# Token attention, then six layers of windowed attention with gated feed-forward

A Trainium2 kernel in Tile, and a series of changes to it. Each change is traced through the code, then its result is given.

The kernel first runs a small-head attention over 8 units of two batch rows, software-pipelined by `merge`, and leaves the normalised, transposed result in the resident tiles `xg`. It then makes one pass per tile over 6 layers of 32 tiles: `stage_p` projects q, k and v on the tensor engine, queued transposes line up q, k and the probabilities, `stage_s` forms masked scores and exponentials, `stage_v` applies them to v, and `stage_w` adds the output projection back into `xg`. `stage_f` runs the gated feed-forward on two batch rows at a time (the last two rows of the last layer singly) and, in the last layer, writes the output. Each stage except `stage_x` is a generator, and `merge` interleaves their steps by the key `(c + off) / n`, which fixes the code order. Rotating SBUF slots and eight PSUM banks split over pools carry the data; dependency tracking over that code order supplies the semaphores.

## The inputs

The reference program's inputs, by name, type and shape:

~~~text
L0_attn_x: float32 [16, 256, 128]
L0_attn_W_qkv: float32 [128, 384]
L0_attn_ln_gamma: float32 [8]
L0_attn_ln_beta: float32 [8]
L0_attn_W_proj: float32 [128, 128]
L0_attn_b_proj: float32 [128]
L0_ffn_Wqkv: float32 [6, 128, 3072]
L0_ffn_q_scale: float32 [6, 64]
L0_ffn_k_scale: float32 [6, 64]
L0_ffn_Wo: float32 [6, 1024, 128]
L0_ffn_ln_g: float32 [6, 128]
L0_ffn_ln_b: float32 [6, 128]
L0_ffn_W1: float32 [6, 128, 682]
L0_ffn_b1: float32 [6, 682]
L0_ffn_W2: float32 [6, 341, 128]
L0_ffn_b2: float32 [6, 128]
~~~

## The kernel

This version passes the check below.

~~~python
from contextlib import ExitStack
import numpy as np
import concourse.bass as bass
import concourse.tile as tile
from concourse import mybir
from concourse.masks import make_identity
from concourse._compat import with_exitstack
F32 = mybir.dt.float32
FR = mybir.dt.float32r
HP = mybir.dt.float16
BF = mybir.dt.bfloat16
AF = mybir.ActivationFunctionType
ALU = mybir.AluOpType
AX = mybir.AxisListType
PSUM = bass.MemoryType.PSUM
DEPTH = 6
LAYERS = 6
WB = 2
NV = 4
NSUM = 8
LAG_S, LAG_P, LAG_V, LAG_W = 1, 2, 3, 4
OFF_S, OFF_V, OFF_W, OFF_F = 1.1, 0.16, 0.9, 0.0
LOAD_AT = 9
LASTG = 1
TAIL = True
SPLIT = (2, 3, 2, 1)
SPLIT0 = (2, 2, 2, 1, 1)
USE = dict(p=0, t=1, v=1, s=2, w=3, f=3)
LQ0, LH0, LS0, LO0, LN0 = 2, 4, 6, 7, 9
F0 = (0.3, 0.3, 0.6, 0.4, 0.6, 0.3)
NB = 16
NG = 4
GB = 4
H = 16
EPS = 1e-5
CHUNKS = ((0, 128), (128, 128), (256, 85))
QPRE = 2.0
KPRE = 4.0
MASK = 1e30
VPRE = 16.0
WOPRE = 64.0
WPRE = 64.0
@with_exitstack
def kernel_body(
    ctx: ExitStack,
    tc: tile.TileContext,
    x_in,
    w0,
    g0,
    be0,
    wp0,
    bp0,
    wqkv,
    qsc,
    ksc,
    wo,
    lng,
    lnb,
    w1,
    b1,
    w2,
    b2,
    tabs,
    masks,
    out,
):
    nc = tc.nc
    V, S, G, T = nc.vector, nc.scalar, nc.gpsimd, nc.tensor
    dma = nc.sync.dma_start
    const = ctx.enter_context(tc.tile_pool(name="const", bufs=1))
    dpool = ctx.enter_context(tc.tile_pool(name="dram", bufs=1, space=bass.MemoryType.DRAM))
    ident = const.tile([128, 128], F32, name="ident")
    make_identity(nc, ident)
    onesm = const.tile([128, 128], F32, name="onesm")
    G.memset(onesm, 1.0 / 128.0)
    center = const.tile([128, 128], F32, name="center")
    V.tensor_tensor(center, ident, onesm, ALU.subtract)
    epst = const.tile([128, 1], F32, name="epst")
    G.memset(epst, EPS)
    tiny = const.tile([128, 1], F32, name="tiny")
    G.memset(tiny, 1e-36)
    xg = [const.tile([128, GB, 257], F32, name=f"xg{g}") for g in range(NG)]
    for g in range(NG):
        G.memset(xg[g][64:128, :, 0:1], 0.0)
    r1d = [dpool.tile([128, 8, 128], F32, name=f"r1d{g}") for g in range(NG)]
    wpool = ctx.enter_context(tc.tile_pool(name="wpool", bufs=1))
    w2t = wpool.tile([128, 3, 128], F32, name="w2t")
    G.memset(w2t, 0.0)
    b1t = wpool.tile([128, 2, 3], F32, name="b1t")
    G.memset(b1t, 0.0)
    w1hl = wpool.tile([128, 2, 2, 384], FR, name="w1hl")
    wohl = wpool.tile([128, 2, 8, 128], HP, name="wohl")
    b2t = wpool.tile([128, 1], F32, name="b2t")
    wq = [wpool.tile([128, 2, 512], HP, name=f"wqkv{n}") for n in range(6)]
    tqs = {}
    def load_qkv(i, n):
        raw = wpool.tile([128, 512], F32, name="wraw", bufs=2)
        dma(raw, wqkv[i][:, n * 512 : n * 512 + 512])
        S.activation(wq[n][:, 0], raw, AF.Copy, scale=WPRE)
        V.scalar_tensor_tensor(wq[n][:, 1], raw, WPRE, wq[n][:, 0], ALU.mult, ALU.subtract)
    def load_tq(i):
        tq = wpool.tile([128, 2, 2, 2, 2, 32], F32, name="tq", bufs=2)
        raw = wpool.tile([128, 512], F32, name="wraw", bufs=2)
        tab = raw.rearrange("p (s j f g d) -> p s j f g d", s=2, j=2, f=2, g=2)
        dma(tab, tabs)
        raw = wpool.tile([128, 512], F32, name="wraw", bufs=2)
        for s, src in ((0, qsc), (1, ksc)):
            rep = raw[:, s * 64 : s * 64 + 64]
            dma(rep, src[i].partition_broadcast(128))
            for pt in range(2):
                V.tensor_tensor(
                    tq[:, s, pt],
                    tab[:, s, pt],
                    rep.rearrange("p (f o d) -> p f o d", f=2, o=1).to_broadcast([128, 2, 2, 32]),
                    ALU.mult,
                )
        tqs[i] = tq
    def load_wo(i):
        for hb in range(2):
            rawf = wpool.tile([128, 4, 128], F32, name="wraw", bufs=2)
            dma(rawf, wo[i][:, hb * 4 : hb * 4 + 4])
            S.activation(wohl[:, 0, hb * 4 : hb * 4 + 4], rawf, AF.Copy, scale=WOPRE)
            V.scalar_tensor_tensor(
                wohl[:, 1, hb * 4 : hb * 4 + 4], rawf, WOPRE, wohl[:, 0, hb * 4 : hb * 4 + 4], ALU.mult, ALU.subtract
            )
    def column(dst, src):
        dma(dst, src.rearrange("(f o) -> f o", o=1))
    def load_w1(i, bank):
        gb = wpool.tile([128, 2], F32, name="gb", bufs=1)
        column(gb[:, 0:1], lng[i])
        column(gb[:, 1:2], lnb[i])
        for t in range(2):
            raw = wpool.tile([128, 512], F32, name="wraw", bufs=2)
            G.memset(raw[:, 341:384], 0.0)
            dma(raw[:, 0:341], w1[i][:, t * 341 : t * 341 + 341])
            for n, (a, k) in enumerate(CHUNKS):
                column(b1t[0:k, t, n : n + 1], b1[i][t * 341 + a : t * 341 + a + k])
            pm = bank()
            for n in range(3):
                T.matmul(
                    pm[:, n : n + 1], raw[:, n * 128 : n * 128 + 128], gb[:, 1:2], start=(n == 0), stop=(n == 2)
                )
            V.tensor_tensor(b1t[:, t], b1t[:, t], pm[:, 0:3], ALU.add)
            V.tensor_scalar(raw[:, 0:384], raw[:, 0:384], gb[:, 0:1], None, ALU.mult)
            pm = bank()
            T.matmul(pm[:, 0:384], center, raw[:, 0:384], start=True, stop=True)
            S.copy(raw[:, 0:384], pm[:, 0:384])
            V.tensor_copy(w1hl[:, 0, t], raw[:, 0:384])
            G.tensor_tensor(w1hl[:, 1, t], raw[:, 0:384], w1hl[:, 0, t].bitcast(F32), ALU.subtract)
    def load_w2(i):
        for n, (a, k) in enumerate(CHUNKS):
            dma(w2t[0:k, n], w2[i][a : a + k])
        column(b2t, b2[i])
    S.preload_act_table_set("natural_log_exp_and_others")
    def merge(parts):
        todo = []
        for off, n, gen in parts:
            for c in range(n):
                todo.append(((c + off) / n, len(todo), gen))
        for _, _, gen in sorted(todo, key=lambda e: e[:2]):
            next(gen, None)
    def first_attention(p1, p2, p3, pqp, psp0, pop, pyp, ptp=None):
        ptp = ptp or pyp
        def rsqrt(dst, src, scale):
            if dst.shape[1] != 128:
                S.activation(dst, src, AF.Ln, bias=epst, scale=scale)
                S.activation(dst, dst, AF.Exp, scale=-0.5)
                return
            n = dst.shape[1]
            a = p3.tile([128, n], F32, name=f"rqa{n}")
            b = p3.tile([128, n], F32, name=f"rqb{n}")
            V.tensor_scalar(b, src, scale, EPS, ALU.mult, ALU.add)
            S.activation(a, b, AF.Ln)
            S.activation(a, a, AF.Exp, scale=-0.5)
            V.tensor_tensor(b, b, a, ALU.mult)
            V.tensor_tensor(b, b, a, ALU.mult)
            V.tensor_scalar(b, b, -0.5, 1.5, ALU.mult, ALU.add)
            V.tensor_tensor(dst, b, a, ALU.mult)
        def row_stats(xt, pre):
            mu = p3.tile([128, 4], F32, name=f"{pre}mu")
            rs = p3.tile([128, 4], F32, name=f"{pre}rs")
            sq = p3.tile([128, 128], F32, name="sq0")
            for t in range(4):
                S.activation(sq, xt[:, t], AF.Copy, scale=-1.0 / 128.0, accum_out=mu[:, t : t + 1])
            for t in range(4):
                S.activation(sq, xt[:, t], AF.Square, bias=mu[:, t : t + 1], accum_out=rs[:, t : t + 1])
            rsqrt(rs, rs, 1.0 / 128.0)
            return mu, rs
        U = {}
        class Unit:
            pass
        def load_x(u):
            e = U[u] = Unit()
            e.xt = p3.tile([128, 4, 128], F32, name="xt", bufs=5)
            dma(e.xt, x_in[2 * u : 2 * u + 2].rearrange("b (j t) c -> t (b j) c", j=2))
        w0r = p1.tile([128, 384], F32, name="w0r", bufs=1)
        load_x(0)
        dma(w0r, w0)
        wp = p3.tile([128, 2, 128], F32, name="wp", bufs=1)
        for c in range(2):
            dma(wp[c * 64 : c * 64 + 64], wp0)
        gam = p1.tile([128, 8], F32, name="gam", bufs=1)
        bet = p1.tile([128, 8], F32, name="bet", bufs=1)
        bpt = p3.tile([128, 128], F32, name="bpt", bufs=1)
        dma(gam, g0.partition_broadcast(128))
        dma(bet, be0.partition_broadcast(128))
        dma(bpt, bp0.partition_broadcast(128))
        pm = pqp.tile([128, 512], F32, name="pq")
        T.matmul(pm[:, 0:384], onesm, w0r, start=True, stop=True)
        V.tensor_tensor(w0r, w0r, pm[:, 0:384], ALU.subtract)
        w3 = w0r[:, 0:256].rearrange("p (h d) -> p h d", d=8)
        wm = p1.tile([128, 32], F32, name="wm", bufs=1)
        V.tensor_reduce(wm, w3, AX.X, ALU.add)
        V.tensor_scalar(wm, wm, 0.125, None, ALU.mult)
        V.tensor_tensor(w3, w3, wm.unsqueeze(2).to_broadcast([128, 32, 8]), ALU.subtract)
        w0hl = p1.tile([128, 2, 384], FR, name="w0hl", bufs=1)
        V.tensor_copy(w0hl[:, 0], w0r)
        V.tensor_tensor(w0hl[:, 1], w0r, w0hl[:, 0].bitcast(F32), ALU.subtract)
        NV0 = 12
        v0 = [p3.tile([128, 2, 8, 18], HP, name=f"v0_{t}", bufs=1) for t in range(NV0)]
        for t in range(NV0):
            G.memset(v0[t][:, 0, :, 16:18], 1.0)
            G.memset(v0[t][:, 1, :, 16:18], 0.0)
        def stage_load(u):
            if u:
                load_x(u)
            e = U[u]
            _, e.rs = row_stats(e.xt, "a")
            e.rv = p1.tile([128, 4], F32, name="rv")
            V.tensor_scalar(e.rv, e.rs, VPRE, None, ALU.mult)
            yield
            e.xnt = p1.tile([128, 2, 4, 128], FR, name="xnt")
            pt = ptp.tile([128, 4, 128], F32, name="pt" if ptp is not pyp else "py")
            for t in range(4):
                T.transpose(pt[:, t], e.xt[:, t], ident)
            S.copy(e.xnt[:, 0], pt)
            V.tensor_tensor(e.xnt[:, 1], pt, e.xnt[:, 0].bitcast(F32), ALU.subtract)
            G.tensor_tensor(e.xt, e.xt, bpt.unsqueeze(1).to_broadcast([128, 4, 128]), ALU.add)
            yield
        def stage_qkv(u):
            e = U[u]
            e.qk = p1.tile([128, 4, 256], F32, name="qk")
            for t in range(4):
                pq = pqp.tile([128, 512], F32, name="pq")
                for n, (a, b) in enumerate(((0, 0), (0, 1), (1, 0))):
                    T.matmul(pq[:, 0:384], e.xnt[:, a, t], w0hl[:, b], start=(n == 0), stop=(n == 2))
                S.activation(e.qk[:, t], pq[:, 0:256], AF.Copy, scale=e.rs[:, t : t + 1])
                v = v0[(4 * u + t) % NV0]
                pv = pq[:, 256:384].rearrange("p (m e) -> p m e", m=8)
                rv = e.rv[:, t : t + 1]
                S.activation(v[:, 0, :, 0:16], pv, AF.Copy, scale=rv)
                V.scalar_tensor_tensor(v[:, 1, :, 0:16], pv, rv, v[:, 0, :, 0:16], ALU.mult, ALU.subtract)
                yield
            qk3 = e.qk.rearrange("p t (h d) -> p (t h) d", d=8)
            sq = p1.tile([128, 128, 8], F32, name="sqk")
            S.activation(sq, qk3, AF.Square)
            sm = p1.tile([128, 128], F32, name="sm")
            V.tensor_reduce(sm, sq, AX.X, ALU.add)
            rsqrt(sm, sm, 0.125)
            V.tensor_tensor(qk3, qk3, sm.unsqueeze(2).to_broadcast([128, 128, 8]), ALU.mult)
            G.tensor_tensor(qk3, qk3, gam.unsqueeze(1).to_broadcast([128, 128, 8]), ALU.mult)
            G.tensor_tensor(qk3, qk3, bet.unsqueeze(1).to_broadcast([128, 128, 8]), ALU.add)
            yield
        def stage_heads(u):
            e = U[u]
            e.hl = []
            for s in range(2):
                src = e.qk[:, :, s * 128 : s * 128 + 128].rearrange("p t (h d) -> p t h d", d=8)
                hl = p1.tile([128, 4, 16, 4, 8], HP, name=f"hl{s}")
                for t in range(4):
                    hi, lo = hl[:, t, :, 0], hl[:, t, :, 2 if s else 1]
                    S.copy(hi, src[:, t])
                    G.tensor_tensor(lo, src[:, t], hi, ALU.subtract)
                    if s:
                        V.tensor_copy(hl[:, t, :, 1:4:2], hl[:, t, :, 0:3:2])
                    else:
                        V.tensor_copy(hl[:, t, :, 2:4], hl[:, t, :, 0:2])
                tr = p2.tile([128, 4, 4, 128], HP, name=f"tr{s}")
                nc.sync.dma_start_transpose(
                    tr.rearrange("p t i q -> p (t i) q"), hl.rearrange("p t h a d -> p (t h a d)")
                )
                e.hl.append(tr)
                yield
        def stage_soft(u, n2):
            e = U[u]
            p0 = p2.tile([128, 2, 8, 128], F32, name="p0")
            for n in range(2):
                t = 2 * n2 + n
                for jj in range(2):
                    ps = psp0.tile([128, 4, 2, 64], F32, name="ps")
                    for i in range(4):
                        for c in range(2):
                            cols = slice(64 * c, 64 * c + 64)
                            for vp in range(2):
                                r = slice(64 * jj + 32 * vp, 64 * jj + 32 * vp + 32)
                                T.matmul(
                                    ps[64 * vp : 64 * vp + 64, i, c],
                                    e.hl[0][r, t, i, cols],
                                    e.hl[1][r, t, i, cols],
                                    start=True,
                                    stop=True,
                                )
                    nm = p2.tile([128, 8], F32, name="nm0", bufs=4)
                    psf = ps.rearrange("p i c k -> p (i c) k")
                    V.tensor_reduce(nm, psf, AX.X, ALU.max)
                    V.tensor_tensor(
                        p0[:, n, 4 * jj : 4 * jj + 4].rearrange("p i (c k) -> p (i c) k", c=2),
                        psf,
                        nm.unsqueeze(2).to_broadcast([128, 8, 64]),
                        ALU.subtract,
                    )
                    yield
            e.pt = {}
            for n in range(2):
                pf = p0[:, n]
                S.activation(pf, pf, AF.Exp)
                ph = p2.tile([128, 2, 8, 128], HP, name="ph")
                S.copy(ph[:, 0], pf)
                G.tensor_tensor(ph[:, 1], pf, ph[:, 0], ALU.subtract)
                e.pt[n] = p3.tile([128, 16, 128], HP, name="pt0", bufs=3)
                nc.sync.dma_start_transpose(e.pt[n], ph.rearrange("p l m k -> p (l m k)"))
                yield
        def stage_out(u, n2):
            e = U[u]
            for n in range(2):
                t = 2 * n2 + n
                pt0 = e.pt[n]
                v = v0[(4 * u + t) % NV0]
                o0 = p3.tile([128, 2, 8, 8], F32, name="o0")
                for c in range(2):
                    r = slice(64 * c, 64 * c + 64)
                    po = pop.tile([128, 8, 18], F32, name="po")
                    for gm in range(8):
                        p = gm % 4 * 2 + gm // 4
                        for q, (a, b) in enumerate(((0, 0), (0, 1), (1, 0))):
                            T.matmul(po[:, p], pt0[r, a * 8 + gm], v[r, b, p], start=(q == 0), stop=(q == 2))
                    rc = p3.tile([128, 8], F32, name="rc0")
                    V.reciprocal(rc, po[:, :, 16])
                    for hp in range(2):
                        h = slice(64 * hp, 64 * hp + 64)
                        V.tensor_tensor(
                            o0[h, c],
                            po[h, :, hp * 8 : hp * 8 + 8],
                            rc[h].unsqueeze(2).to_broadcast([64, 8, 8]),
                            ALU.mult,
                        )
                yield
                py = pyp.tile([128, 512], F32, name="py")
                T.transpose(py[:, 0:128], o0.rearrange("p c a b -> p (c a b)"), ident)
                ot0 = p3.tile([128, 128], F32, name="ot0")
                S.copy(ot0, py[:, 0:128])
                py = pyp.tile([128, 512], F32, name="py")
                for c in range(2):
                    r = slice(64 * c, 64 * c + 64)
                    for hp in range(2):
                        T.matmul(
                            py[r, 0:128],
                            ot0[r, hp * 64 : hp * 64 + 64],
                            wp[r, hp],
                            start=(hp == 0),
                            stop=(hp == 1),
                        )
                V.scalar_tensor_tensor(e.xt[:, t], py[:, 0:128], 1.0 / VPRE, e.xt[:, t], ALU.mult, ALU.add)
                yield
        def stage_norm(u):
            e = U[u]
            g, hb = divmod(u, 2)
            dma(r1d[g][:, 4 * hb : 4 * hb + 4], e.xt)
            mu, rs = row_stats(e.xt, "b")
            xn = p3.tile([128, 4, 128], F32, name="xn")
            V.tensor_tensor(mu, mu, rs, ALU.mult)
            for t in range(4):
                S.activation(xn[:, t], e.xt[:, t], AF.Identity, bias=mu[:, t : t + 1], scale=rs[:, t : t + 1])
            yield
            pt = ptp.tile([128, 4, 128], F32, name="pt" if ptp is not pyp else "py")
            for t in range(4):
                T.transpose(pt[:, t], xn[:, t], ident)
            pb = pt.rearrange("p (b j) t -> p b (j t)", j=2)
            S.copy(xg[g][0:64, 2 * hb : 2 * hb + 2, 0:256], pb[0:64])
            S.copy(xg[g][64:128, 2 * hb : 2 * hb + 2, 1:257], pb[64:128])
            yield
        NU = 8
        for k in range(2 * NU + LN0):
            parts = []
            for lag, step, off, n, stage in (
                (0, 2, F0[0], 2, stage_load),
                (LH0, 2, F0[1], 2, stage_heads),
                (LQ0, 2, F0[2], 5, stage_qkv),
                (LS0, 1, F0[3], 6, stage_soft),
                (LO0, 1, F0[4], 4, stage_out),
                (LN0, 2, F0[5], 2, stage_norm),
            ):
                m, n2 = divmod(k - lag, 2)
                if 0 <= m < NU and (step == 1 or n2 == 0):
                    parts.append((off, n, stage(m, n2) if step == 1 else stage(m)))
            merge(parts)
            if LAYERS and LOAD_AT < k < LOAD_AT + 7:
                load_qkv(0, k - LOAD_AT - 1)
            if LAYERS and k == LOAD_AT + 7:
                load_tq(0)
                load_wo(0)
                load_w1(0, lambda: pqp.tile([128, 512], F32, name="pq"))
                load_w2(0)
    def layernorm_half(sq, dst, src, bank):
        pm = bank()
        n = src.shape[1]
        T.matmul(pm.rearrange("p (b t) -> p b t", b=n), center, src, start=True, stop=True)
        S.activation(sq, pm, AF.Square)
        pm = bank()
        T.matmul(pm, onesm, sq, start=True, stop=True)
        S.activation(sq, pm, AF.Ln, bias=epst)
        S.activation(sq, sq, AF.Exp, scale=-0.5)
        V.tensor_tensor(
            dst.rearrange("p (b t) -> p b t", b=n), src, sq.rearrange("p (b t) -> p b t", b=n), ALU.mult
        )
    with ExitStack() as st:
        fas = [st.enter_context(tc.tile_pool(name=f"fa{n}", bufs=2)) for n in range(3)]
        fps = [
            st.enter_context(tc.tile_pool(name=f"fp{n}", bufs=k, space=PSUM)) for n, k in enumerate(SPLIT0)
        ]
        first_attention(*fas, *fps)
    banks = [ctx.enter_context(tc.tile_pool(name=f"bank{n}", bufs=k, space=PSUM)) for n, k in enumerate(SPLIT)]
    def bank(kind):
        n = USE[kind]
        return banks[n].tile([128, 512], F32, name=f"bank{n}")
    front = ctx.enter_context(tc.tile_pool(name="front", bufs=WB))
    keep = ctx.enter_context(tc.tile_pool(name="keep", bufs=1))
    work = ctx.enter_context(tc.tile_pool(name="work", bufs=WB))
    identr = keep.tile([128, 128], FR, name="identr")
    V.tensor_copy(identr, ident)
    identb = keep.tile([128, 128], BF, name="identb")
    V.tensor_copy(identb, ident)
    maskf = keep.tile([128, 2, 64], F32, name="maskf")
    dma(maskf, masks)
    maskb = keep.tile([128, 2, 64], BF, name="maskb")
    V.tensor_copy(maskb, maskf)
    vbs = [keep.tile([128, 2, 8, 65], F32, name=f"vb{n}") for n in range(NV)]
    for n in range(NV):
        G.memset(vbs[n][:, :, :, 64:65], WPRE / VPRE)
    vw0 = [keep.tile([128, 8, 65], F32, name=f"vw0_{n}") for n in range(4)]
    for n in (0, 2):
        G.memset(vw0[n], 0.0)
    tiles = {}
    total = LAYERS * 32
    class Tl:
        pass
    def stage_x(t):
        i, r = divmod(t, 32)
        g, r = divmod(r, 8)
        b, j = divmod(r, 2)
        d = tiles[t] = Tl()
        d.t, d.i, d.g, d.b, d.j = t, i, g, b, j
        if j == 0:
            xhl = front.tile([128, 2, 2, 4, 32], HP, name="xhl", bufs=2)
            xb = xg[g][:, b, 0:256].rearrange("p (j w t) -> p j w t", j=2, w=4)[:, :, ::-1]
            S.copy(xhl[:, 0], xb)
            G.tensor_tensor(xhl[:, 1], xb, xhl[:, 0], ALU.subtract)
            d.xhl = xhl.rearrange("p a j s t -> p a j (s t)")
        else:
            d.xhl = tiles[t - 1].xhl
    turns = []
    def turn(k):
        for f in turns[:k]:
            f()
        del turns[:k]
    def turned(src, dst, mb):
        hold = []
        def one(m):
            if m == 0:
                hold.append(bank("t").rearrange("p (m q) -> p m q", q=128))
            tc.keep_in_program_order(T.transpose(hold[0][:, m], src[:, m], ident))
            if m == 3:
                S.copy(dst[:, mb * 4 : mb * 4 + 4], hold[0])
        turns.extend((lambda m=m: one(m)) for m in range(4))
    def project(d, n):
        pp = bank("p")
        for q, (a, c) in enumerate(((0, 0), (0, 1), (1, 0))):
            mm = T.matmul(pp, d.xhl[:, a, d.j], wq[n][:, c], start=(q == 0), stop=(q == 2))
            if q:
                tc.keep_in_program_order(mm)
            turn(2 if q == 1 else 1)
        if d.t % 32 == 31 and d.i + 1 < LAYERS:
            load_qkv(d.i + 1, n)
        return pp
    def stage_p(t):
        d = tiles[t]
        tq = tqs[d.i]
        d.nat = {}
        for s in (1, 0):
            r = front.tile([128, 16], F32, name="r", bufs=3)
            mcs = []
            for hb in range(2):
                pp = project(d, 2 * s + hb)
                p4 = pp.rearrange("p (h f d) -> p h f d", f=2, d=32)
                prod = front.tile([128, 8, 2, 2, 32], F32, name="mc", bufs=2)
                V.tensor_tensor(
                    prod,
                    p4.unsqueeze(3).to_broadcast([128, 8, 2, 2, 32]),
                    tq[:, s, d.j].unsqueeze(1).to_broadcast([128, 8, 2, 2, 32]),
                    ALU.mult,
                )
                mc = front.tile([128, 8, 64], F32, name="sum", bufs=NSUM)
                m2 = prod.rearrange("p h f g d -> p h f (g d)")
                sq = front.tile([128, 8, 64], F32, name="sq")
                S.activation(sq, pp.rearrange("p (h d) -> p h d", d=64), AF.Square)
                V.tensor_reduce(r[:, hb * 8 : hb * 8 + 8], sq, AX.X, ALU.add)
                G.tensor_tensor(mc, m2[:, :, 0], m2[:, :, 1], ALU.add)
                mcs.append(mc)
                if hb == 0:
                    yield
            S.activation(r, r, AF.Ln, bias=tiny)
            S.activation(r, r, AF.Exp, scale=-0.5)
            G.tensor_scalar(r, r, 1e12 / WPRE, None, ALU.min)
            for hb in range(2):
                mc = mcs[hb]
                rb = r[:, hb * 8 : hb * 8 + 8]
                G.tensor_tensor(mc, mc, rb.unsqueeze(2).to_broadcast([128, 8, 64]), ALU.mult)
            d.nat[s] = mcs
            yield
        d.vb = vb = vbs[t % NV]
        for hb in range(2):
            pp = project(d, 4 + hb)
            S.copy(
                vb[:, :, hb * 4 : hb * 4 + 4, 0:64],
                pp.rearrange("p (m a d) -> p a m d", a=2, d=64),
            )
            if hb == 0:
                yield
        d.v31 = work.tile([128, 8, 65], F32, name="v31", bufs=4)
        d.vw2 = work.tile([128, 8, 65], F32, name="vw2", bufs=4)
        d.vw0 = vw0[t % 4]
        dma(d.v31[64:128], vb[0:64, 1])
        dma(d.v31[0:64], vb[64:128, 0])
        for a in range(2):
            dma(d.vw2[64 * a : 64 * a + 64], vb[32:96, a])
            dma(d.vw0[64 * a : 64 * a + 32], vb[96:128, a])
            if d.j:
                dma(d.vw0[64 * a + 32 : 64 * a + 64], tiles[t - 1].vb[0:32, a])
        yield
    def line_up(t):
        if 0 <= t - LAG_S < total:
            d = tiles[t - LAG_S]
            d.kt = front.tile([128, 8, 128], F32, name="kt", bufs=4)
            d.qt = front.tile([128, 8, 128], F32, name="qt", bufs=2)
            for s, dst in ((1, d.kt), (0, d.qt)):
                for hb in range(2):
                    turned(d.nat[s][hb].rearrange("p (m a) d -> p m (a d)", a=2), dst, hb)
        if 0 <= t - LAG_P < total:
            d = tiles[t - LAG_P]
            d.pt = work.tile([128, 8, 128], F32, name="pt", bufs=2)
            for mb in range(2):
                turned(d.p[:, mb * 4 : mb * 4 + 4].rearrange("p m a k -> p m (a k)"), d.pt, mb)
    def stage_s(t):
        d = tiles[t]
        pss = []
        for a in range(2):
            ps = bank("s").rearrange("p (m k) -> p m k", k=64)
            T.matmul(
                ps,
                identb,
                maskb[:, d.j].unsqueeze(1).to_broadcast([128, 8, 64]),
                start=True,
                stop=False,
                skip_group_check=True,
            )
            pss.append(ps)
        for m in range(8):
            for s in range(4):
                for a in range(2):
                    r = slice(64 * a, 64 * a + 64)
                    q = slice(32 * s, 32 * s + 32)
                    n = 2 if s < 3 else 1
                    T.matmul(
                        pss[a][q, m, 0 : 32 * n],
                        d.qt[r, m, q],
                        d.kt[r, m, 32 * s : 32 * s + 32 * n],
                        start=False,
                        stop=False,
                        skip_group_check=True,
                    )
                if s == 3 and d.j:
                    for a in range(2):
                        r = slice(64 * a, 64 * a + 64)
                        T.matmul(
                            pss[a][q, m, 32:64],
                            d.qt[r, m, q],
                            tiles[t - 1].kt[r, m, 0:32],
                            start=False,
                            stop=False,
                            skip_group_check=True,
                        )
        nms = []
        for a in range(2):
            nm = work.tile([128, 8], FR, name="nm", bufs=4)
            V.tensor_reduce(nm, pss[a], AX.X, ALU.max, negate=True)
            nms.append(nm)
        yield
        d.p = work.tile([128, 8, 2, 64], F32, name="p", bufs=2)
        for a in range(2):
            T.matmul(
                pss[a],
                identr,
                nms[a].unsqueeze(2).to_broadcast([128, 8, 64]),
                start=False,
                stop=True,
                skip_group_check=True,
            )
            S.activation(d.p[:, :, a], pss[a], AF.Exp)
        yield
    def drain():
        for _ in range(6):
            turn(4)
            yield
    def stage_v(t):
        d = tiles[t]
        ohl = work.tile([128, 2, 8, 2, 64], HP, name="ohl", bufs=2)
        vv = {
            (0, 0): d.vb[:, 0],
            (2, 1): d.vb[:, 1],
            (0, 1): d.v31,
            (2, 0): d.v31,
            (1, 0): d.vw2,
            (1, 1): d.vw2,
            (3, 0): d.vw0,
            (3, 1): d.vw0,
        }
        for mb in range(2):
            po = [bank("v")[:, 0:260].rearrange("p (m d) -> p m d", d=65) for a in range(2)]
            for m in range(4):
                for s in range(4):
                    for a in range(2):
                        r = slice(64 * a, 64 * a + 64)
                        q = slice(32 * s, 32 * s + 32)
                        mm = mb * 4 + m
                        T.matmul(po[a][q, m], d.pt[r, mm, q], vv[s, a][r, mm], start=True, stop=True)
            of = work.tile([128, 4, 2, 64], F32, name="of", bufs=2)
            for a in range(2):
                rc = work.tile([128, 4], F32, name="rc", bufs=4)
                V.reciprocal(rc, po[a][:, :, 64])
                V.tensor_tensor(
                    of[:, :, a], po[a][:, :, 0:64], rc.unsqueeze(2).to_broadcast([128, 4, 64]), ALU.mult
                )
            h = slice(mb * 4, mb * 4 + 4)
            S.copy(ohl[:, 0, h], of)
            G.tensor_tensor(ohl[:, 1, h], of, ohl[:, 0, h], ALU.subtract)
            if mb:
                d.ot = work.tile([128, 2, 8, 128], HP, name="ot", bufs=2)
                nc.sync.dma_start_transpose(
                    d.ot.rearrange("p l m q -> p (l m) q"), ohl.rearrange("p l m a d -> p (l m a d)")
                )
            yield
    def stage_w(t):
        d = tiles[t]
        py = bank("w")
        n = 0
        for m in range(8):
            for l, e in ((0, 0), (0, 1), (1, 0)):
                T.matmul(py[:, 0:128], wohl[:, e, m], d.ot[:, l, m], start=(n == 0), stop=(n == 23))
                n += 1
        yv = py[:, 0:128].rearrange("p (s t) -> p s t", t=32)
        for a in range(2):
            r = slice(64 * a, 64 * a + 64)
            c0 = 128 * d.j + a
            xv = xg[d.g][r, d.b, c0 : c0 + 128].rearrange("p (w t) -> p w t", t=32)[:, ::-1]
            V.scalar_tensor_tensor(xv, yv[r], 1.0 / (VPRE * WOPRE), xv, ALU.mult, ALU.add)
        if t % 32 == 31 and d.i + 1 < LAYERS:
            load_wo(d.i + 1)
        yield
    def emit_out(b, nb):
        g, k = divmod(b, GB)
        n = 2 * nb
        pool, name, bufs = (front, "sum", NSUM) if b >= NB - 2 else (work, "of", 2)
        r1 = pool.tile([128, 4, 128], F32, name=name, bufs=bufs)[:, 0:n]
        dma(r1, r1d[g][:, 2 * k : 2 * k + n])
        pool, name, bufs = (front, "sum", NSUM) if b >= NB - 2 else (work, "gt", 1)
        yt = pool.tile([128, 12 if name == "gt" else 4, 128], F32, name=name, bufs=bufs)[:, 0:n]
        for a in range(2):
            r = slice(64 * a, 64 * a + 64)
            pm = bank("p")[:, 0:256].rearrange("p (t c) -> p t c", c=64)[:, 0:n]
            for t in range(n):
                c0 = t % 2 * 128 + a
                T.transpose(pm[:, t], xg[g][r, k + t // 2, c0 : c0 + 128], ident[r, r])
            V.tensor_tensor(yt[:, :, r], pm, r1[:, :, r], ALU.add)
        dma(out[b : b + nb].rearrange("b (j t) c -> t (b j) c", j=2), yt)
    def stage_f(i, b, nb):
        last = i == LAYERS - 1
        final = b + nb == NB
        w = 256 * nb
        turn = []
        def psum():
            kind = "f"
            if last and b == NB - 1:
                turn.append(0)
                kind = "tvf"[len(turn) % 3]
            elif last and b >= NB - 2 * LASTG:
                kind = "p"
            return bank(kind)[:, 0:w]
        g, k = divmod(b, GB)
        if last and b == NB - 1:
            xhl = front.tile([128, 2, 512], FR, name="mc", bufs=2)[:, :, 0:w]
            xf = front.tile([128, 512], F32, name="sum", bufs=NSUM)[:, 0:w]
        else:
            xhl = work.tile([128, 2, 512], FR, name="xnhl", bufs=1)[:, :, 0:w]
            xf = None
        gt = work.tile([128, 3, 512], F32, name="gt", bufs=1)[:, :, 0:w]
        if xf is None:
            xf = gt[:, 1]
        layernorm_half(gt[:, 0], xf, xg[g][:, k : k + nb, 0:256], psum)
        S.copy(xhl[:, 0], xf)
        V.tensor_tensor(xhl[:, 1], xf, xhl[:, 0].bitcast(F32), ALU.subtract)
        yield
        def proj(t, n):
            pm = psum()
            for q, (a, c) in enumerate(((0, 0), (0, 1), (1, 0))):
                T.matmul(pm, w1hl[:, c, t, n * 128 : n * 128 + 128], xhl[:, a], start=(q == 0), stop=(q == 2))
            return pm
        for n in range(3):
            pm = proj(1, n)
            S.activation(gt[:, n], pm, AF.Identity, bias=b1t[:, 1, n : n + 1])
            if n < 2:
                yield
        gi = S.activation(gt, gt, AF.Gelu)
        if not (last and final):
            with tc.issue_after(gi.ins), tc.high_priority():
                S.preload_act_table_set("natural_log_exp_and_others")
        yield
        for n in range(3):
            pm = proj(0, n)
            V.scalar_tensor_tensor(gt[:, n], pm, b1t[:, 0, n : n + 1], gt[:, n], ALU.add, ALU.mult)
            if n < 2:
                yield
        if final and not last:
            load_w1(i + 1, lambda: bank("f"))
        yield
        pm = psum()
        for n in range(3):
            T.matmul(pm, w2t[:, n], gt[:, n], start=(n == 0), stop=(n == 2))
        yv = pm.rearrange("p (b t) -> p b t", b=nb)
        for a in range(2):
            r = slice(64 * a, 64 * a + 64)
            xv = xg[g][r, k : k + nb, a : a + 256]
            V.scalar_tensor_tensor(xv, yv[r], b2t[r], xv, ALU.add, ALU.add)
        if final and not last:
            load_w2(i + 1)
        if last:
            emit_out(b, nb)
        yield
    ffn = None
    for t in range(total + LAG_W + 8 if LAYERS else 0):
        if t == 0:
            stage_x(0)
        if t + 1 < total:
            if (t + 1) % 32 == 0:
                load_tq((t + 1) // 32)
            stage_x(t + 1)
        line_up(t)
        parts = []
        if t >= total:
            parts.append((0.0, 6, drain()))
        for lag, off, n, stage in (
            (0, 0.0, 6, stage_p),
            (LAG_S, OFF_S, 2, stage_s),
            (LAG_V, OFF_V, 2, stage_v),
            (LAG_W, OFF_W, 1, stage_w),
        ):
            if 0 <= t - lag < total:
                parts.append((off, n, stage(t - lag)))
        f = t - LAG_W - 4
        if TAIL and f == total - 6:
            parts.append((OFF_F, 8, stage_f(LAYERS - 1, NB - 2, 1)))
        if TAIL and f == total - 4:
            ffn = stage_f(LAYERS - 1, NB - 1, 1)
        elif 0 <= f < total and f % 4 == 0:
            ffn = stage_f(f // 32, f // 4 % 8 * 2, 2)
        if ffn:
            parts.append((OFF_F, 2, ffn))
        merge(parts)
    if not LAYERS:
        for hg in range(2 * NG):
            emit_out(2 * hg, 2)
def _constants():
    f = np.float32
    half = np.arange(0, 64, 2, dtype=f)
    inv_freq = (f(1.0) / np.power(f(10000.0), (half / f(64)).astype(f))).astype(f)
    t = np.arange(256, dtype=f)
    ang = (t[:, None] * inv_freq[None, :]).astype(f)
    cos = np.cos(ang.astype(np.float64))
    sin = np.sin(ang.astype(np.float64))
    base = ((half + f(0.4 * 64)) / f(1.4 * 64)).astype(f).astype(np.float64)
    power = ((t - 128) / 16).astype(np.float64)
    scale = base[None, :] ** power[:, None]
    tabs = np.zeros((128, 2, 2, 2, 2, 32), f)
    order = np.concatenate([np.arange(32 * w, 32 * w + 32) for w in (3, 2, 1, 0)])
    for pt in range(2):
        rows = pt * 128 + order
        for s in range(2):
            m = scale[rows] * QPRE if s == 0 else KPRE / scale[rows]
            tabs[:, s, pt, 0, 0] = tabs[:, s, pt, 1, 1] = cos[rows] * m
            tabs[:, s, pt, 0, 1] = sin[rows] * m
            tabs[:, s, pt, 1, 0] = -sin[rows] * m
    i = np.arange(32)[:, None]
    k = np.arange(32)[None, :]
    both = np.concatenate([k > i, k < i], 1)
    first = np.concatenate([k > i, k < 32 + 0 * i], 1)
    masks = np.stack([np.concatenate([both] * 3 + [last]) for last in (first, both)], 1)
    return {"tabs": tabs, "masks": np.where(masks, -MASK, 0.0).astype(f)}
_INS = [
    "L0_attn_x",
    "L0_attn_W_qkv",
    "L0_attn_ln_gamma",
    "L0_attn_ln_beta",
    "L0_attn_W_proj",
    "L0_attn_b_proj",
    "L0_ffn_Wqkv",
    "L0_ffn_q_scale",
    "L0_ffn_k_scale",
    "L0_ffn_Wo",
    "L0_ffn_ln_g",
    "L0_ffn_ln_b",
    "L0_ffn_W1",
    "L0_ffn_b1",
    "L0_ffn_W2",
    "L0_ffn_b2",
]
_OUTS = [((16, 256, 128), "float32")]
def kernel(**inputs):
    import concourse.bacc as _bacc
    from concourse.bass_utils import run_bass_kernel_spmd as _run
    nc = _bacc.Bacc("TRN2", target_bir_lowering=False, num_devices=1)
    arrays, args = {}, []
    def add(name, a):
        a = np.ascontiguousarray(a)
        arrays[name] = a
        args.append(nc.dram_tensor(name, a.shape, mybir.dt.from_np(a.dtype), kind="ExternalInput").ap())
    for name in _INS:
        a = np.asarray(inputs[name])
        if name == "L0_attn_W_proj":
            a = a.reshape(8, 2, 8, 128).transpose(0, 2, 1, 3).reshape(64, 2, 128)
        if name == "L0_ffn_Wo":
            a = a.reshape(DEPTH, 8, 128, 128).transpose(0, 2, 1, 3)
        add(f"in_{name}_dram", a)
    for name, a in _constants().items():
        add(f"const_{name}_dram", a)
    for i, (shape, dtype) in enumerate(_OUTS):
        dt = mybir.dt.from_np(np.dtype(dtype))
        args.append(nc.dram_tensor(f"out_{i}_dram", shape, dt, kind="ExternalOutput").ap())
    with tile.TileContext(nc, schedule_with_timeline_sim=True) as tc:
        kernel_body(tc, *args)
    r = _run(nc, [arrays], core_ids=[0])
    got = tuple(r.results[0][f"out_{i}_dram"] for i in range(len(_OUTS)))
    return got[0]
~~~

## The check

Each version is built for the chip and then run in the instruction-level simulator with its race detector on. The run must end, and the outputs must be finite and agree with the reference within bounds. A version can fail by a data race (a PSUM bank conflict among them), a semaphore race, a deadlock, NaN or inf, wrong values, a read of memory that it has not written, or a refusal by the build. The simulator fills memory that was never written with NaN and refuses most reads of bytes that still belong to an earlier tile. Tile gives a tile its slot at its first write; tiles of one tag take their slots in the order in which the code first writes them, while other ready work may be reordered; a deadlock over slots is found when the kernel is built.

## Change 1, to the kernel above

~~~diff
--- before.py
+++ after.py
@@ -16,10 +16,10 @@
 DEPTH = 6
 LAYERS = 6
 WB = 2
-NV = 4
+NV = 3
 NSUM = 8
-LAG_S, LAG_P, LAG_V, LAG_W = 1, 2, 3, 4
-OFF_S, OFF_V, OFF_W, OFF_F = 1.1, 0.16, 0.9, 0.0
+LAG_T, LAG_S, LAG_V, LAG_W = 1, 1, 2, 4
+OFF_T, OFF_S, OFF_V, OFF_W, OFF_F = -2.5, 1.0, 0.3, 0.5, 0.0
 LOAD_AT = 9
 LASTG = 1
 TAIL = True
@@ -91,13 +91,13 @@
     w1hl = wpool.tile([128, 2, 2, 384], FR, name="w1hl")
     wohl = wpool.tile([128, 2, 8, 128], HP, name="wohl")
     b2t = wpool.tile([128, 1], F32, name="b2t")
-    wq = [wpool.tile([128, 2, 512], HP, name=f"wqkv{n}") for n in range(6)]
+    wq = [wpool.tile([128, 2, 512], FR, name=f"wqkv{n}") for n in range(6)]
     tqs = {}
     def load_qkv(i, n):
         raw = wpool.tile([128, 512], F32, name="wraw", bufs=2)
         dma(raw, wqkv[i][:, n * 512 : n * 512 + 512])
-        S.activation(wq[n][:, 0], raw, AF.Copy, scale=WPRE)
-        V.scalar_tensor_tensor(wq[n][:, 1], raw, WPRE, wq[n][:, 0], ALU.mult, ALU.subtract)
+        V.tensor_copy(wq[n][:, 0], raw)
+        G.tensor_tensor(wq[n][:, 1], raw, wq[n][:, 0].bitcast(F32), ALU.subtract)
     def load_tq(i):
         tq = wpool.tile([128, 2, 2, 2, 2, 32], F32, name="tq", bufs=2)
         raw = wpool.tile([128, 512], F32, name="wraw", bufs=2)
@@ -436,10 +436,9 @@
     V.tensor_copy(maskb, maskf)
     vbs = [keep.tile([128, 2, 8, 65], F32, name=f"vb{n}") for n in range(NV)]
     for n in range(NV):
-        G.memset(vbs[n][:, :, :, 64:65], WPRE / VPRE)
-    vw0 = [keep.tile([128, 8, 65], F32, name=f"vw0_{n}") for n in range(4)]
-    for n in (0, 2):
-        G.memset(vw0[n], 0.0)
+        G.memset(vbs[n][:, :, :, 64:65], 1.0 / VPRE)
+    vw0 = [keep.tile([128, 8, 65], F32, name=f"vw0_{j}") for j in range(2)]
+    G.memset(vw0[0], 0.0)
     tiles = {}
     total = LAYERS * 32
     class Tl:
@@ -451,34 +450,17 @@
         d = tiles[t] = Tl()
         d.t, d.i, d.g, d.b, d.j = t, i, g, b, j
         if j == 0:
-            xhl = front.tile([128, 2, 2, 4, 32], HP, name="xhl", bufs=2)
+            xhl = front.tile([128, 2, 2, 4, 32], FR, name="xhl", bufs=2)
             xb = xg[g][:, b, 0:256].rearrange("p (j w t) -> p j w t", j=2, w=4)[:, :, ::-1]
             S.copy(xhl[:, 0], xb)
-            G.tensor_tensor(xhl[:, 1], xb, xhl[:, 0], ALU.subtract)
+            G.tensor_tensor(xhl[:, 1], xb, xhl[:, 0].bitcast(F32), ALU.subtract)
             d.xhl = xhl.rearrange("p a j s t -> p a j (s t)")
         else:
             d.xhl = tiles[t - 1].xhl
-    turns = []
-    def turn(k):
-        for f in turns[:k]:
-            f()
-        del turns[:k]
-    def turned(src, dst, mb):
-        hold = []
-        def one(m):
-            if m == 0:
-                hold.append(bank("t").rearrange("p (m q) -> p m q", q=128))
-            tc.keep_in_program_order(T.transpose(hold[0][:, m], src[:, m], ident))
-            if m == 3:
-                S.copy(dst[:, mb * 4 : mb * 4 + 4], hold[0])
-        turns.extend((lambda m=m: one(m)) for m in range(4))
     def project(d, n):
         pp = bank("p")
         for q, (a, c) in enumerate(((0, 0), (0, 1), (1, 0))):
-            mm = T.matmul(pp, d.xhl[:, a, d.j], wq[n][:, c], start=(q == 0), stop=(q == 2))
-            if q:
-                tc.keep_in_program_order(mm)
-            turn(2 if q == 1 else 1)
+            T.matmul(pp, d.xhl[:, a, d.j], wq[n][:, c], start=(q == 0), stop=(q == 2))
         if d.t % 32 == 31 and d.i + 1 < LAYERS:
             load_qkv(d.i + 1, n)
         return pp
@@ -526,9 +508,9 @@
             )
             if hb == 0:
                 yield
-        d.v31 = work.tile([128, 8, 65], F32, name="v31", bufs=4)
-        d.vw2 = work.tile([128, 8, 65], F32, name="vw2", bufs=4)
-        d.vw0 = vw0[t % 4]
+        d.v31 = work.tile([128, 8, 65], F32, name="v31", bufs=2)
+        d.vw2 = work.tile([128, 8, 65], F32, name="vw2", bufs=2)
+        d.vw0 = vw0[d.j]
         dma(d.v31[64:128], vb[0:64, 1])
         dma(d.v31[0:64], vb[64:128, 0])
         for a in range(2):
@@ -537,19 +519,18 @@
             if d.j:
                 dma(d.vw0[64 * a + 32 : 64 * a + 64], tiles[t - 1].vb[0:32, a])
         yield
-    def line_up(t):
-        if 0 <= t - LAG_S < total:
-            d = tiles[t - LAG_S]
-            d.kt = front.tile([128, 8, 128], F32, name="kt", bufs=4)
-            d.qt = front.tile([128, 8, 128], F32, name="qt", bufs=2)
-            for s, dst in ((1, d.kt), (0, d.qt)):
-                for hb in range(2):
-                    turned(d.nat[s][hb].rearrange("p (m a) d -> p m (a d)", a=2), dst, hb)
-        if 0 <= t - LAG_P < total:
-            d = tiles[t - LAG_P]
-            d.pt = work.tile([128, 8, 128], F32, name="pt", bufs=2)
-            for mb in range(2):
-                turned(d.p[:, mb * 4 : mb * 4 + 4].rearrange("p m a k -> p m (a k)"), d.pt, mb)
+    def stage_t(t):
+        d = tiles[t]
+        d.kt = front.tile([128, 8, 128], F32, name="kt", bufs=4)
+        d.qt = front.tile([128, 8, 128], F32, name="qt", bufs=2)
+        for s, dst in ((1, d.kt), (0, d.qt)):
+            for hb in range(2):
+                pt = bank("t").rearrange("p (m q) -> p m q", q=128)
+                src = d.nat[s][hb].rearrange("p (m a) d -> p m (a d)", a=2)
+                for m in range(4):
+                    T.transpose(pt[:, m], src[:, m], ident)
+                S.copy(dst[:, hb * 4 : hb * 4 + 4], pt)
+                yield
     def stage_s(t):
         d = tiles[t]
         pss = []
@@ -607,9 +588,12 @@
             )
             S.activation(d.p[:, :, a], pss[a], AF.Exp)
         yield
-    def drain():
-        for _ in range(6):
-            turn(4)
+        d.pt = work.tile([128, 8, 128], F32, name="pt", bufs=2)
+        for mb in range(2):
+            pb = bank("t").rearrange("p (m q) -> p m q", q=128)
+            for m in range(4):
+                T.transpose(pb[:, m], d.p[:, mb * 4 + m].rearrange("p a k -> p (a k)"), ident)
+            S.copy(d.pt[:, mb * 4 : mb * 4 + 4], pb)
             yield
     def stage_v(t):
         d = tiles[t]
@@ -753,13 +737,11 @@
             if (t + 1) % 32 == 0:
                 load_tq((t + 1) // 32)
             stage_x(t + 1)
-        line_up(t)
         parts = []
-        if t >= total:
-            parts.append((0.0, 6, drain()))
         for lag, off, n, stage in (
             (0, 0.0, 6, stage_p),
-            (LAG_S, OFF_S, 2, stage_s),
+            (LAG_T, OFF_T, 4, stage_t),
+            (LAG_S, OFF_S, 4, stage_s),
             (LAG_V, OFF_V, 2, stage_v),
             (LAG_W, OFF_W, 1, stage_w),
         ):
~~~

The change moves `wq` and `xhl` from `HP` to `FR`, drops the `WPRE` scaling at load, replaces the queued `turned` transposes with `stage_t` and a longer `stage_s`, and shortens lags and buffer counts. Two things are to be checked: whether each `vbs`, `vw0`, `v31` and `vw2` buffer is read by `stage_v` before `stage_p` refills it, and whether `vb` and its ones column share one scale.

`stage_p` has six steps at keys c/6. The last two, 0.667 and 0.833, write `vbs[t % NV]`, and the last also fills `v31`, `vw2` and `vw0`. `stage_v` of tile t-2 runs in the same pass at 0.15 and 0.65. `vbs[t % 3]` last belonged to t-3, read a pass earlier. `vw0[d.j]` and the replaced slots of `v31` and `vw2` belonged to t-2, whose reads end at 0.65. `stage_w` of t-4, at 0.5, likewise frees `ot` before 0.65. Every reader stands in code before the write that replaces its data. `stage_t` ends at 0.125, ahead of `stage_s` at 0.25, and every `t` and `v` bank is emptied in the step that fills it.

`load_qkv` now copies `raw` unscaled, so `vb` holds plain v beside a ones column of `1.0 / VPRE`. The reciprocal yields VPRE over the sum, and `1.0 / (VPRE * WOPRE)` in `stage_w` removes both factors. `mc` and `r` come from the same unscaled `pp`; the clamp binds only at norms under 6.4e-11. `wq` and `xhl` are both `FR`, so the matmul operands match.

Verdict: it passes the check.

Result: the version passed the check.

## Change 2, on top of change 1

~~~diff
--- before.py
+++ after.py
@@ -23,9 +23,9 @@
 LOAD_AT = 9
 LASTG = 1
 TAIL = True
-SPLIT = (2, 3, 2, 1)
+SPLIT = (2, 1, 2, 2, 1)
 SPLIT0 = (2, 2, 2, 1, 1)
-USE = dict(p=0, t=1, v=1, s=2, w=3, f=3)
+USE = dict(p=0, t=1, s=2, v=3, w=4, f=4)
 LQ0, LH0, LS0, LO0, LN0 = 2, 4, 6, 7, 9
 F0 = (0.3, 0.3, 0.6, 0.4, 0.6, 0.3)
 NB = 16
@@ -39,7 +39,6 @@
 MASK = 1e30
 VPRE = 16.0
 WOPRE = 64.0
-WPRE = 64.0
 @with_exitstack
 def kernel_body(
     ctx: ExitStack,
@@ -457,10 +456,27 @@
             d.xhl = xhl.rearrange("p a j s t -> p a j (s t)")
         else:
             d.xhl = tiles[t - 1].xhl
+    turns = []
+    def turn(k):
+        for f in turns[:k]:
+            f()
+        del turns[:k]
+    def turned(src, dst, mb):
+        hold = []
+        def one(m):
+            if m == 0:
+                hold.append(bank("t").rearrange("p (m q) -> p m q", q=128))
+            tc.keep_in_program_order(T.transpose(hold[0][:, m], src[:, m], ident))
+            if m == 3:
+                S.copy(dst[:, mb * 4 : mb * 4 + 4], hold[0])
+        turns.extend((lambda m=m: one(m)) for m in range(4))
     def project(d, n):
         pp = bank("p")
         for q, (a, c) in enumerate(((0, 0), (0, 1), (1, 0))):
-            T.matmul(pp, d.xhl[:, a, d.j], wq[n][:, c], start=(q == 0), stop=(q == 2))
+            mm = T.matmul(pp, d.xhl[:, a, d.j], wq[n][:, c], start=(q == 0), stop=(q == 2))
+            if q:
+                tc.keep_in_program_order(mm)
+            turn(2 if q == 1 else 1)
         if d.t % 32 == 31 and d.i + 1 < LAYERS:
             load_qkv(d.i + 1, n)
         return pp
@@ -492,7 +508,7 @@
                     yield
             S.activation(r, r, AF.Ln, bias=tiny)
             S.activation(r, r, AF.Exp, scale=-0.5)
-            G.tensor_scalar(r, r, 1e12 / WPRE, None, ALU.min)
+            G.tensor_scalar(r, r, 1e12, None, ALU.min)
             for hb in range(2):
                 mc = mcs[hb]
                 rb = r[:, hb * 8 : hb * 8 + 8]
~~~

The change splits the PSUM banks into five pools, removes `WPRE`, sets the clamp on `r` to `1e12`, and adds `turns`, `turn`, `turned` and `keep_in_program_order` calls in `project`. Two things are to be checked: whether the ordered matmuls in `project` can always be scheduled with one `t` bank shared by `stage_t` and `stage_s`, and whether every transpose is still issued while `turn` reads `turns`.

The pools hold 2 + 1 + 2 + 2 + 1 = 8 tiles of 2 KiB, the eight banks that the Trainium skill's page "PSUM — Partial Sum Buffer" gives. `project` fills `pp` from `d.xhl` and `wq[n]`, written by earlier code, and every reader of `pp` follows in the same step of `stage_p`. `stage_t` and `stage_s` each write four transposes and the emptying `S.copy` before they yield, and `stage_f` reads each `psum()` tile in the step that fills it. When a tile claims the `t` bank, all uses of the previous one stand earlier in code. Keeping matmuls in program order adds only edges from earlier to later, so no circle forms through the `t` bank.

`turns` starts empty, and the one append is the `turns.extend` inside `turned`, which nothing calls. `stage_t` calls `T.transpose` directly 16 times per tile and `stage_s` 8 times. `turn(k)` loops over an empty slice, and all 24 are still issued. With unscaled weights and ones of `1.0 / VPRE`, the clamp of `1e12` needs no `WPRE`.

Verdict: it passes the check.

Result: the version passed the check.

## Change 3, on top of change 1

~~~diff
--- before.py
+++ after.py
@@ -23,9 +23,9 @@
 LOAD_AT = 9
 LASTG = 1
 TAIL = True
-SPLIT = (2, 3, 2, 1)
+SPLIT = (2, 1, 2, 2, 1)
 SPLIT0 = (2, 2, 2, 1, 1)
-USE = dict(p=0, t=1, v=1, s=2, w=3, f=3)
+USE = dict(p=0, t=1, s=2, v=3, w=4, f=4)
 LQ0, LH0, LS0, LO0, LN0 = 2, 4, 6, 7, 9
 F0 = (0.3, 0.3, 0.6, 0.4, 0.6, 0.3)
 NB = 16
@@ -39,7 +39,6 @@
 MASK = 1e30
 VPRE = 16.0
 WOPRE = 64.0
-WPRE = 64.0
 @with_exitstack
 def kernel_body(
     ctx: ExitStack,
@@ -492,7 +491,7 @@
                     yield
             S.activation(r, r, AF.Ln, bias=tiny)
             S.activation(r, r, AF.Exp, scale=-0.5)
-            G.tensor_scalar(r, r, 1e12 / WPRE, None, ALU.min)
+            G.tensor_scalar(r, r, 1e12, None, ALU.min)
             for hb in range(2):
                 mc = mcs[hb]
                 rb = r[:, hb * 8 : hb * 8 + 8]
~~~

The change divides the PSUM banks into five pools, giving `t` one bank and `v` two of its own, removes the constant `WPRE`, and sets the clamp on `r` to `1e12`. Two things are to be checked: whether the single `t` bank can be released between all its users in `stage_t`, `stage_s` and `stage_f`, and whether no remaining line needs `WPRE` or its scale.

Pool 1 has one bank. In a pass `stage_t` takes it four times and `stage_s` twice; each time four transposes fill it and one `S.copy` empties it before the `yield`. The copies' targets rotate too: `kt` of t-1 replaces t-5, `qt` replaces t-3, and `pt` replaces t-3, all last read in earlier passes. `stage_f` takes `t` only for the last batch row, on calls 3, 6 and 9 of `psum()`, reading each in its own step; it starts at pass `total` + 4, while `stage_t` and `stage_s` end at pass `total`. Each claim of the bank therefore waits only on code printed before it, and no circle can form. `v` has two banks for the two `po` tiles of `stage_v`.

`load_qkv` copies `raw` unscaled, the ones column is `1.0 / VPRE`, and the clamp is now `1e12`. `pp` is the plain projection, so `r` is one over its norm and the clamp sets a floor of 1e-12. `1.0 / (VPRE * WOPRE)` in `stage_w` undoes the remaining factors. The name `WPRE` has no use left.

Verdict: it passes the check.

Result: the version passed the check.

## Change 4, to the kernel above

~~~diff
--- before.py
+++ after.py
@@ -510,7 +510,7 @@
                     yield
             S.activation(r, r, AF.Ln, bias=tiny)
             S.activation(r, r, AF.Exp, scale=-0.5)
-            G.tensor_scalar(r, r, 1e12 / WPRE, None, ALU.min)
+            G.tensor_scalar(r, r, 1e12, None, ALU.min)
             for hb in range(2):
                 mc = mcs[hb]
                 rb = r[:, hb * 8 : hb * 8 + 8]
~~~

The change raises the upper clamp on `r` in `stage_p` from `1e12 / WPRE` to `1e12`, while `load_qkv` still scales the weights by `WPRE`. Two things are to be checked: whether the values of `r` that reach the clamp give results within bounds under either limit, and whether the product of `mc` and `r` stays finite and independent of `WPRE`.

`r` is the sum of squares of one head's 64 entries of `pp`, plus 1e-36, to the power -0.5, so it is at most 1e18 before the `min`. `pp` carries the factor 64 from `load_qkv`. The old limit is 1e12 / 64 = 1.5625e10 and the new one 1e12; they differ only where the norm of `pp` is below 6.4e-11. Each entry is an fp32 sum over 128 channels with weights raised 64-fold, and fp32 rounding of terms near one is about 6e-8. A head vector of such terms lies far above that norm; for one that is exactly zero, `mc` is zero and the product is zero under either limit.

`mc` is built from the same `pp` times `tq`, so it carries 64 while the unclamped `r` carries 1/64; their product has no `WPRE`. The clamp only lowers `r`, so no entry of `pp` times `r` exceeds one in size by more than rounding and the product is bounded by the tables. `vb` keeps 64 beside its ones column `WPRE / VPRE`, which `r` does not touch.

Verdict: it passes the check.

Result: the version passed the check.
